# A change to a kernel

A Trainium2 kernel in Tile. Each change is traced through the code before it is run; then its result is given, and at the end why.

## The inputs

From the reference program:

~~~python
kernel_name = 'mk_gnn_resnorm_d1_gnn_r8_d3ed68'
~~~

The reference program's inputs, by name, type and shape:

~~~text
x: float32 [12500, 256]
src: int32 [212500]
dst: int32 [212500]
L0_gnn_W_gc: float32 [256, 256]
L0_gnn_b_gc: float32 [256]
L0_gnn_W_res: float32 [256, 256]
L0_gnn_b_res: float32 [256]
L0_gnn_Wg: float32 [256, 64]
L0_gnn_bg: float32 [64]
L0_gnn_w1: float32 [64, 256, 512]
L0_gnn_b1: float32 [64, 512]
L0_gnn_w2: float32 [64, 512, 256]
L0_gnn_b2: float32 [64, 256]
L0_gnn_gamma: float32 [256]
L0_gnn_beta: float32 [256]
~~~

## The kernel

This version passes the check below. Parts that the changes do not touch are left out, as marked.

~~~python
import heapq
from contextlib import ExitStack
import concourse.bass as bass
import concourse.tile as tile
from concourse import mybir
from concourse._compat import with_exitstack
F32 = mybir.dt.float32
F16 = mybir.dt.float16
BF16 = mybir.dt.bfloat16
I32 = mybir.dt.int32
U32 = mybir.dt.uint32
AF = mybir.ActivationFunctionType
ALU = mybir.AluOpType
AX = mybir.AxisListType
PSUM = bass.MemoryType.PSUM
DRAM = bass.MemoryType.DRAM
P = 128
N = 12500
D = 256
H = 512
E = 64
CAP = 1024
EPS = 1e-5
M = 212500
NT = (N + P - 1) // P
NP = NT * P
RAG = N - (NT - 1) * P
EP = 125
EC = M // EP
G = 25
GA = 8
GD = G - GA
KG = EC // G
CK = 4
SW = 78
SEG = -(-EC // SW)
RK = 8
GR = 12
HG = 27
HC = HG * GR
HE = HC * P
L = 1624
NL = -(-(M - HE) // L)
UG = HG + NL
MC = UG * GR
SKIP = L - GR * P
BITS = SKIP.bit_length()
LAST = M - HE - (NL - 1) * L
assert LAST <= GR * P
ROWS = MC - (GR - -(-LAST // P))
PA = 40
CA = PA * GR
PW = 14 * P
NPW = 2 * NP // PW
SL = 64
WAYS = 4
SUB = GR // WAYS
W = P // WAYS
UW = UG * WAYS
HW = HG * WAYS
L_PART = SUB * P + 64 // WAYS
LAST_ROWS = ROWS - (UG - 1) * GR
ORDER = [e % WAYS * SUB + e // WAYS for e in range(GR)]
ORDER_LAST = sorted(range(LAST_ROWS), key=lambda r: (r % SUB, r // SUB))
def row_of(c):
    g, e = divmod(c, GR)
    return (ORDER_LAST if g == UG - 1 else ORDER)[e]
NE = 104
EA, EARLY = 40, 20
EX = 16
ET = 56
NOWHERE = 2 * NP
BEHIND = (1 << 14) - 1
MARK = 256
SHIFT = 23
H_STEP = (SUB * P * N << 8) // M
L_STEP = (L * N << 8) // M
K_STEP = (L_PART * N << 8) // M
L_FROM = HE * N // M
D1 = D + 1
def center(g, k):
    if g < HG:
        return (H_STEP * (g * WAYS + k)) >> 8
    return L_FROM + ((L_STEP * (g - HG) + K_STEP * k) >> 8)
def first_node(g, k=0):
    return min(max(center(g, k) - SL, 0), N - W)
def last_node(g, k):
    return min(center(g, k) + SL, N - W)
TU = 16
TA = 56
NA = TA * P
ZR = NP - NA
TOKENS_A = [
    29, 28, 27, 25, 24, 23, 22, 22, 21, 20, 20, 19, 19, 19, 19, 19, 19, 18, 18, 18, 17, 17,
    16, 16, 15, 15, 15, 15, 14, 14, 14, 14, 14, 13, 13, 13, 13, 13, 12, 12, 12, 11, 11, 11,
    11, 11, 11, 10, 10, 10, 10, 10, 9, 9, 9, 8, 8, 8, 8, 8, 8, 7, 7, 7,
]
TOKENS_B = [
    24, 21, 20, 20, 18, 17, 17, 16, 16, 15, 15, 16, 15, 15, 15, 14, 14, 14, 13, 13, 13, 13,
    12, 12, 12, 11, 12, 11, 11, 11, 11, 11, 10, 11, 10, 9, 9, 9, 10, 9, 9, 8, 8, 8, 8, 8, 8,
    7, 7, 7, 7, 7, 7, 7, 7, 7, 7, 6, 6, 6, 6, 6, 5, 5,
]
ORDER_B = [p // 2 + p % 2 * (E // 2) for p in range(E)]
SIZES_B = [TOKENS_B[r] for r in ORDER_B]
MOST_A = TOKENS_A[0] * TU
assert MOST_A <= 4 * P
WIDE = 3
RPE = CAP // P
NSLOT = E * RPE
RPT = 4
NFAST = E * RPT
assert MOST_A <= RPT * P and TOKENS_B[0] * TU <= RPT * P
WROW = 2 * H + 4 * D + 4
OUTSIDE = 1000000.0
GROUPS = [(t, 7) for t in range(0, 91, 7)] + [(91, 6)]
UNITS = TA // 4
D2 = D + 2
LOADS = [(t, 8) for t in range(0, 96, 8)] + [(96, 1), (97, 1)]
NODES_B = [(t, 4) for t in range(TA, 96, 4)] + [(96, 1), (97, 1)]
DL = D + E
def pieces_of(sizes, most):
    parts = []
    for i, size in enumerate(sizes):
        tiles = -(-size * TU // P)
        k = -(-tiles // most)
        b = 0
        for j in range(k):
            m = (tiles - b + k - j - 1) // (k - j)
            parts.append((i, b, min(m * P, size * TU - b * P)))
            b += m
    return parts
@with_exitstack
def gnn_moe_kernel(
    ctx: ExitStack,
    tc: tile.TileContext,
    x: bass.AP,
    src: bass.AP,
    dst: bass.AP,
    w_gc: bass.AP,
    w_res: bass.AP,
    b_gc: bass.AP,
    b_res: bass.AP,
    wg: bass.AP,
    bg: bass.AP,
    wpack: bass.AP,
    b2: bass.AP,
    gamma: bass.AP,
    beta: bass.AP,
    out: bass.AP,
):
    nc = tc.nc
    V, S, T, GP = nc.vector, nc.scalar, nc.tensor, nc.gpsimd
    DVE, SP = mybir.EngineType.DVE, mybir.EngineType.SP
    EVERY = {
        mybir.EngineType.PE, DVE, mybir.EngineType.Activation, mybir.EngineType.Pool, SP,
    }
    dram = ctx.enter_context(tc.tile_pool(name="dram", bufs=1, space=DRAM))
    const = ctx.enter_context(tc.tile_pool(name="const", bufs=1))
    h_d = dram.tile([N, D], F32, name="h_d")
    xa_d = dram.tile([NA, D2], F32, name="xa_d")
    xb_d = dram.tile([N - NA, D2], F32, name="xb_d")
    xw_d = dram.tile([ZR, DL], F32, name="xw_d")
    oa_d = dram.tile([sum(TOKENS_A) * TU, D], F32, name="oa_d")
    og_d = dram.tile([E * CAP + P, D], F32, name="og_d")
    acc_d = dram.tile([1 + NPW, P, PW], F32, name="acc_d")
    z_d = dram.tile([2 * ZR + E * CAP, D], F32, name="z_d")
    def rows(t):
        return P if t < NT - 1 else RAG
    def whole(ap):
        return ap[: (NT - 1) * P].rearrange("(t p) d -> p t d", p=P)
    def part_of(ap, t0, n):
        if t0 < NT - 1:
            return whole(ap)[:, t0 : t0 + n]
        return ap[t0 * P : N].rearrange("(t p) d -> p t d", t=1)
    r_in = const.tile([P, NT], F32)
    d_in = const.tile([P, NT], F32)
    root = const.tile([P, NT], F32)
    d_out = const.tile([P, NT], F32)
    route = ctx.enter_context(tc.tile_pool(name="route", bufs=1))
    total = route.tile([P, E], F32)
    tables = route.tile([P, 2, 2, NSLOT], I32)
    snd = route.tile([P, NSLOT], BF16)
    total_a = route.tile([P, E], F32)
    slot_a = route.tile([P, NSLOT], I32)
    pos_a = route.tile([P, 2, TA], I32)
    ix_a = route.tile([P, 2, TA], F32)
    rk_a = route.tile([P, 2, TA], F32)
# ... lines 188 to 192 left out
    slot, sorted_ = tables[:, 0], tables[:, 1]
# ... lines 194 to 237 left out
        of = [(y[s * up : s * up + r, :n], slice(s * n, (s + 1) * n)) for s in range(sides)]
# ... lines 239 to 243 left out
    ps2 = sums.enter_context(tc.tile_pool(name="s_ps2", bufs=2, space=PSUM))
    ps1 = sums.enter_context(tc.tile_pool(name="s_ps1", bufs=1, space=PSUM))
# ... lines 246 to 249 left out
    tab = ps1.tile([P, NSLOT], F32, name="tab")
    banks = [ps1.tile([P, 4 * P], F32, name=f"bank{i}") for i in range(2)]
    p_banks = [ps1.tile([P, 4 * P], F32, name=f"p{i}") for i in range(2)]
    yp_a = ps1.tile([P, 2, D], F32, name="yp_a")
# ... lines 254 to 261 left out
    line = line_stack.enter_context(tc.tile_pool(name="line", bufs=1))
# ... lines 263 to 334 left out
    slots = const.tile([P, NSLOT], F16)
    GP.iota(
        slots, pattern=[[1, NSLOT]], base=0, channel_multiplier=0,
# ... lines 338 to 362 left out
    before = const.tile([P, P], BF16)
    V.tensor_scalar(before, diff, 0.0, None, op0=ALU.is_gt)
# ... lines 365 to 380 left out
    ix_b, rk_b = (
        v[:, : 2 * (NT - TA)].rearrange("p (k t) -> p k t", k=2) for v in (steps, wrap)
# ... lines 383 to 400 left out
    for k, to in enumerate((src_col, rel)):
        S.copy(f_cols[:, k, :full], g_cols[:, k, :full])
        S.copy(f_cols[:last_n, k, full], g_cols[:last_n, k, full])
        q = ps2.tile([P, 4 * P], F32, name="q")
# ... lines 405 to 431 left out
    def first_row(c, on=None):
# ... lines 433 to 462 left out
    V.scalar_tensor_tensor(key, dst_t, float(P), place, op0=ALU.mult, op1=ALU.add)
# ... lines 464 to 537 left out
    def spread_limits(v, t):
        q = ps2.tile([P, 4 * P], F32, name="q")[:, : v.stop - v.start]
# ... lines 540 to 551 left out
    n0_p = ps2.tile([P, 4 * P], F32, name="q")
# ... lines 553 to 668 left out
    def lend(n, dt, of=None):
# ... lines 670 to 784 left out
        by = 1 << bit
# ... lines 786 to 817 left out
    def give(name, t, k=0.5):
# ... lines 819 to 926 left out
    def turn(g, s, t):
        q = ps2.tile([P, 4 * P], F32, name="q")
# ... lines 929 to 954 left out
    def begin_nodes(t):
        ready = NT if added[0] == UG else first_node(added[0]) // P
        while begun[0] < NT:
# ... lines 958 to 961 left out
            at = max(t, started[0] + (3 * BETWEEN + 4 if begun[0] == TA else between))
# ... lines 963 to 969 left out
    def fetch(t0):
# ... lines 971 to 974 left out
        if t0 < TA:
# ... lines 976 to 984 left out
    def make(t0, t):
        n, r = (2, P) if t0 < NT - 2 else (1, rows(t0))
        u = (t0 - TA + 1) // 2
# ... lines 988 to 993 left out
        def turned(t):
            q = ps2.tile([P, 4 * P], F32, name="q").rearrange("p (i k n) -> p i k n", i=2, k=2)
# ... lines 996 to 1018 left out
    def nodes(t0, n, t):
# ... lines 1020 to 1022 left out
        early = t0 < TA
        v = {}
        def of(name, shape, dt=F32, bufs=None):
# ... lines 1026 to 1033 left out
        def turn_x(t):
            v["q"] = ps2.tile([P, 4 * P], F32, name="q")
# ... lines 1036 to 1081 left out
        def best(t):
# ... lines 1083 to 1087 left out
            if t0 >= TA:
# ... lines 1089 to 1113 left out
        def gates(t):
            e, y = v["less"][:r, :n], v["y"]
            V.tensor_scalar(y[:r, :n, D], e, -0.5, 0.5, op0=ALU.mult, op1=ALU.add)
            if t0 < TA:
# ... lines 1118 to 1141 left out
        def ranks(t):
# ... lines 1143 to 1153 left out
            if t0 + n == TA:
# ... lines 1155 to 1162 left out
        def codes(t):
# ... lines 1164 to 1181 left out
            of_t = slice(t0, t0 + n) if t0 < TA else slice(t0 - TA, t0 - TA + n)
            for to, of_ in zip((ix_a, rk_a) if t0 < TA else (ix_b, rk_b), (ix, rk)):
# ... lines 1184 to 1188 left out
            at = two.tile([P, NFAST], BF16, name="at", bufs=4)
# ... lines 1190 to 1202 left out
        def enter(i, k, at, vals, t):
            for m in range(2):
                T.matmul(
                    tab[:, :NFAST], vals[:r, m], at[:r],
                    start=t0 + i in (0, TA) and k + m == 0,
                    stop=t0 + i in (TA - 1, NT - 1) and k + m == 2,
                )
            if t0 + i == TA - 1 and k == 1:
                at_row(t + 2, pass_a)
        (scale if early else begin)(t)
    at = 0
# ... lines 1214 to 1254 left out
    def order_p(t):
        q = ps2.tile([P, 4 * P], F32, name="q")
# ... lines 1257 to 1300 left out
    def pass_a(t):
# ... lines 1302 to 1345 left out
        for a in range(0, TA, 4):
# ... lines 1347 to 1441 left out
        def turn_rows(q, k0, t):
            z = ps2.tile([P, 4 * P], F32, name="q")
# ... lines 1444 to 1594 left out
    def lay(j, which, t):
        v = l_out[which]
        q = ps2.tile([P, 4 * P], F32, name="q").rearrange("p (a b) -> p a b", b=P)
# ... lines 1598 to 1637 left out
        by = n0_b[:, HW:].rearrange("p (g k) -> p g k", k=WAYS)
# ... lines 1639 to 1659 left out
        V.tensor_single_scalar(junk, v, float(P), op=ALU.is_lt)
# ... lines 1661 to 1790 left out
        at = [(0, CA + 8), (0.24, CA + 96), (0.36, CA + 232), (1, 955)]
# ... lines 1792 to 1826 left out
    with tc.If(unfit > 0), ExitStack() as stack:
# ... lines 1828 to 1841 left out
        def everywhere(e, n):
# ... lines 1843 to 1859 left out
            with tc.For_i(0, NT, 1) as t:
# ... lines 1861 to 1863 left out
                p_c = ps2.tile([P, 4 * P], F32, name="q").rearrange("p (a b) -> p a b", b=P)
                for h in range(2):
                    T.matmul(
                        p_c[:, h], r_c[:, h * P : (h + 1) * P], o_c, start=True, stop=True
                    )
                T.matmul(p_c[:, 2, 0:1], o_c, ones_f[:, 0:1], start=True, stop=True)
                m = acc2[:, :, bass.ds(t * P, P)]
                V.tensor_add(m, p_c[:, 0:2], m)
                m = d_in[:, bass.ds(t, 1)]
                V.tensor_add(m, p_c[:, 2, 0:1], m)
        with tc.For_i(0, M // P * P, P) as e:
            everywhere(e, P)
        everywhere(M // P * P, M % P)
        V.tensor_scalar_max(d_in, d_in, 1.0)
        weight(r_in, d_in, a, b)
        V.tensor_mul(root, d_in, r_in)
        V.memset(rel, -1.0)
        nc.sync.dma_start(
            acc_d[1:].rearrange("a p f -> p a f"), acc.rearrange("p (a f) -> p a f", f=PW)
        )
    nodes_stack = sums.enter_context(ExitStack())
    two = nodes_stack.enter_context(tc.tile_pool(name="s_two", bufs=2))
    gps = [b[:, :DL] for b in banks]
    began_a = [False]
    pps = banks[0][:, DL : DL + 3 * E].rearrange("p (k e) -> p k e", e=E)
    def cleared(pieces):
        for i in pieces:
            _, u = nc.values_load_multi_w_load_instructions(
                unfit_i[0:1, 0:1],
                engines=[SP],
                min_val=0,
                max_val=1,
                skip_runtime_bounds_check_because="unfit_i is a comparison",
            )
            nc.sync.dma_start(
                piece(i), acc_d[bass.ds(u[0] * (i + 1), 1)].rearrange("a p f -> p (a f)")
            )
    with tc.manual_schedule(engines=EVERY):
        fetch(0)
        for i in range(4):
            at_row(
                CA + 4 + 20 * i if i < 3 else make_at(1) + 40,
                lambda t, i=i: cleared([3 + i, NPW - 4 + i]),
            )
        of = [*range(TA, NT - 2, 2), NT - 2, NT - 1]
        for i, t0 in enumerate(of):
            at_row(make_at(i / len(of)), lambda t, t0=t0: make(t0, t))
        nodes_go[0] = True
        begin_nodes(CA)
        go(CA, ROWS)
    nodes_stack.close()
    inner.close()
    phase = tc.manual_schedule(engines=EVERY)
    phase.__enter__()
    def places(tab, blocks, rank, to, held, second, node):
        n = E * blocks
        if rank is not None:
            V.tensor_tensor(
                held.rearrange("p (e b) -> p e b", b=blocks),
                rank.rearrange("p (e b) -> p e b", b=blocks),
                total_a[:, :, None].to_broadcast([P, E, blocks]), op=ALU.add,
            )
        V.scalar_tensor_tensor(held, held, CAP - 0.5, tab, op0=ALU.is_lt, op1=ALU.mult)
        V.tensor_single_scalar(second, held, P * (NT + 1) - 0.5, op=ALU.is_gt)
        V.scalar_tensor_tensor(node, second, float(-NP), held, op0=ALU.mult, op1=ALU.add)
        V.tensor_scalar(slot[:, 0, :n], node, float(-P - NA), 0.0, op0=ALU.add, op1=ALU.max)
        def ends():
            V.tensor_copy(snd[:, :n], second)
            V.scalar_tensor_tensor(to, held, 0.0, to, op0=ALU.is_equal, op1=ALU.mult)
            V.scalar_tensor_tensor(to, second, float(ZR), to, op0=ALU.mult, op1=ALU.add)
            V.tensor_tensor(slot[:, 1, :n], to, slot[:, 0, :n], op=ALU.add)
        return ends
    slots_b = places(
        tab[:, :NFAST], RPT, None, to_b,
        *(h1_a[0][:, k * NFAST : (k + 1) * NFAST] for k in range(3)),
    )
    sums.close()
    edge_stack.close()
    with ExitStack() as stack:
        wp = stack.enter_context(tc.tile_pool(name="w", bufs=3, reuse_waits="tile"))
        one = stack.enter_context(tc.tile_pool(name="x_one", bufs=1, reuse_waits="tile"))
        two = stack.enter_context(tc.tile_pool(name="x_two", bufs=2, reuse_waits="tile"))
        ps1 = stack.enter_context(tc.tile_pool(name="x_ps1", bufs=1, space=PSUM))
        ps2 = stack.enter_context(tc.tile_pool(name="x_ps2", bufs=2, space=PSUM))
        yp_b = ps1.tile([P, 2, D], F32, name="yp")
        outs_b = [0]
        two_outs = [one.tile([P, D], F32, name=f"yo{j}") for j in range(2)]
        REGS = 4
        def load(e, by=nc.sync):
            of_e = wpack[bass.ds(e, 1)].rearrange("a p f -> p (a f)")
            w1 = wp.tile([P, 2 * H], F32, name="w1")
            by.dma_start(w1, of_e[:, : 2 * H])
            b1 = wp.tile([P, 4], F32, name="b1")
            by.dma_start(b1, of_e[:, 2 * H + 4 * D :])
            return w1, b1
        def load_b(e, by=nc.sync):
            of_e = wpack[bass.ds(e, 1)].rearrange("a p f -> p (a f)")
            w2 = wp.tile([P, 4 * D], F32, name="w2")
            by.dma_start(w2, of_e[:, 2 * H : 2 * H + 4 * D])
            bb = wp.tile([P, D], F32, name="bb")
            by.dma_start(bb, b2[bass.ds(e, 1)].to_broadcast([P, D]))
            return w2, bb
        def gather(at, n, of=xb_d):
            xg = []
            for k in range(n):
                g = two.tile([P, D2], F32, name="xg", bufs=13)
                GP.indirect_dma_start(
                    out=g,
                    out_offset=None,
                    in_=of,
                    in_offset=bass.IndirectOffsetOnAxis(ap=at[:, k : k + 1], axis=0),
                )
                xg.append(g)
            return xg
        def turn(xg, m=None, up=0):
            n = len(xg)
            xtp = ps1.tile([P, 2, 4 * P], F32, name="xtp")
            for k in range(n):
                of = up if k == n - 1 else 0
                for c in range(2):
                    T.matmul(
                        xtp[:, c, k * P : (k + 1) * P], xg[k][:, c * P : (c + 1) * P],
                        idents[:, of : of + P], start=True, stop=True, is_transpose=True,
                    )
            xT = two.tile([P, 2, WIDE * P], F32, name="xT")
            m = m or n * P
            V.tensor_copy(xT[:, :, :m], xtp[:, :, :m])
            return xT
        def hidden(w1, b1, xT, m):
            w1 = w1.rearrange("p (c h) -> p c h", h=H)
            h1 = two.tile([P, 4, WIDE * P], F32, name="h1")
            per = 4 if m <= P else 2 if m <= 2 * P else 1
            for j0 in range(0, 4, per):
                if j0 == 2:
                    yield h1
                hp = ps2.tile([P, 4 * P], F32, name="hp", bufs=3)
                of = {
                    j: hp[:, (j - j0) * (4 * P // per) :][:, :m] for j in range(j0, j0 + per)
                }
                for j, v in of.items():
                    for c in range(2):
                        T.matmul(
                            v, w1[:, c, j * P : (j + 1) * P], xT[:, c, :m],
                            start=c == 0, stop=c == 1,
                        )
                for j, v in of.items():
                    S.activation(h1[:, j, :m], v, AF.Gelu, bias=b1[:, j : j + 1])
            yield h1
        def gates_of(xg, second):
            gate = two.tile([P, 4], F32, name="gate", bufs=4)
            for k, g in enumerate(xg):
                V.scalar_tensor_tensor(
                    gate[:, k : k + 1], second[k], g[:, D + 1 :], g[:, D : D + 1],
                    op0=ALU.mult, op1=ALU.add,
                )
            return gate
        def single(v, n):
            return [v[:, k : k + 1] for k in range(n)]
        def products(w2, bb, h1, m, onto=None):
            w2 = w2.rearrange("p (c d) -> p c d", d=D)
            for k in range(-(-m // P)):
                r = min(P, m - k * P)
                yp = yp_b[:, outs_b[0] % 2]
                outs_b[0] += 1
                ends = second_products(yp, h1[:, :, k * P : k * P + r], w2, r)
                if onto and (k + 1) * P >= m:
                    whole_, up = onto
                else:
                    whole_, up = two.tile([P, D], F32, name="yo", bufs=4), 0
                yo = whole_[up : up + r]
                for y, c in ends:
                    V.tensor_add(yo[:, c], y, bb[:r, c])
                yield k, up, r, whole_
        def outputs(w2, bb, at, gate, h1, m, between=None, onto=None):
            for k, up, r, yo in products(w2, bb, h1, m, onto):
                if k and between:
                    between()
                of = slice(up, up + r)
                V.tensor_scalar_mul(yo[of], yo[of], gate[of, k : k + 1])
                if onto and not up and (k + 1) * P >= m:
                    yield
                    continue
                st = GP.indirect_dma_start(
                    out=z_d,
                    out_offset=bass.IndirectOffsetOnAxis(ap=at[k][: up + r], axis=0),
                    in_=yo[: up + r],
                    in_offset=None,
                )
                tc.declare_no_dep(st.ins, group="z", reason="a row of its own for each output")
                tc.add_to_no_dep_group("z", st.ins)
                yield
        def brought(u):
            y = two.tile([P, 4, D2], F32, name="cy")
            nc.sync.dma_start(
                y, xa_d[bass.ds(u * 4 * P, 4 * P)].rearrange("(t p) d -> p t d", p=P)
            )
            return y
        def bring(at, i, k, of=oa_d):
            o = early_co.pop(0) if early_co else two.tile([P, D], F32, name="co", bufs=6)
            GP.indirect_dma_start(
                out=o,
                out_offset=None,
                in_=of,
                in_offset=bass.IndirectOffsetOnAxis(ap=at[:, k, i : i + 1], axis=0),
            )
            return o
        def add(y, o, i, k):
            V.scalar_tensor_tensor(
                y[:, i, :D], o, y[:, i, D + k : D + k + 1], y[:, i, :D],
                op0=ALU.mult, op1=ALU.add,
            )
        def turned_nodes(y, u, h):
            q = ps2.tile([P, 4 * P], F32, name="cq", bufs=2)
            for i in range(4):
                T.transpose(q[:, i * P : (i + 1) * P], y[:, i, h * P : (h + 1) * P], ident)
            to = acc2[:, h, bass.ds(u * 4 * P, 4 * P)]
            yield
            S.copy(to, q)
            yield
            V.bn_stats(stat[:, h, bass.ds(u, 1)].rearrange("p a b -> p (a b)"), to)
            yield
        parts = pieces_of(SIZES_B, WIDE)
        AHEAD = 3
        mate, lone = {}, [q for q, (_, _, m) in enumerate(parts) if 0 < m % P <= P // 2]
        while lone:
            q = lone.pop(0)
            if lone and lone[0] <= q + 2:
                mate[q] = lone.pop(0)
        mate_of = {v: k for k, v in mate.items()}
        shared, onto = {}, {}
        for j, (q, r) in enumerate(mate.items()):
            onto[q], onto[r] = ((two_outs[j % 2], up) for up in (0, P // 2))
        xg, given, given_b, regs, gate = {}, {}, {}, {}, {}
        snd_sorted = one.tile([P, NFAST + 4], F32)
        def columns_of(i):
            i -= i % REGS
            if ("dve", i // REGS) in regs:
                return
            _, regs["dve", i // REGS] = nc.values_load_multi_w_load_instructions(
                exp_b[0:1, 1, i : i + REGS],
                engines=[DVE],
                min_val=0,
                max_val=(E - 1) * RPT,
                skip_runtime_bounds_check_because="exp_b is an order of the experts",
            )
        def weights_of(q):
            if q >= len(parts) or parts[q][1]:
                return
            i = parts[q][0]
            if ("sp", i // REGS) not in regs:
                _, regs["sp", i // REGS] = nc.values_load_multi_w_load_instructions(
                    exp_b[0:1, 0, i // REGS * REGS : i // REGS * REGS + REGS],
                    engines=[SP],
                    min_val=0,
                    max_val=E - 1,
                    skip_runtime_bounds_check_because="exp_b is an order of the experts",
                )
            given[i] = load(regs["sp", i // REGS][i % REGS])
        def second_of(q):
            if q < len(parts) and not parts[q][1]:
                i = parts[q][0]
                given_b[i] = load_b(regs["sp", i // REGS][i % REGS])
        def tiles(q):
            return -(-parts[q][2] // P)
        def columns(q):
            i, b, m = parts[q]
            c = [i * RPT + b + k for k in range(tiles(q))]
            if q in mate_of:
                c[-1] = columns(mate_of[q])[-1]
            return c
        def up_column(to, of, q):
            i, b, m = parts[q]
            c = columns(q)[-1]
            V.tensor_copy(
                to[P // 2 :, c : c + 1],
                of[: P // 2, bass.ds(regs["dve", i // REGS][i % REGS], RPT)][
                    :, b + tiles(q) - 1 : b + tiles(q)
                ],
            )
        def rows_of(q):
            i, b, m = parts[q]
            if b == 0:
                columns_of(i)
                c = regs["dve", i // REGS][i % REGS]
                V.tensor_copy(
                    sorted_[:, 0, i * RPT : (i + 1) * RPT], slot[:, 0, bass.ds(c, RPT)]
                )
            if q in mate:
                columns_of(parts[mate[q]][0])
                up_column(sorted_[:, 0], slot[:, 0], mate[q])
            xg[q] = []
            return [
                lambda c=c: xg[q].extend(gather(sorted_[:, 0, c : c + 1], 1))
                for c in columns(q)[: tiles(q) - (q in mate_of)]
            ]
        def ends_of(q):
# ... lines 2160 to 2167 left out
                up_column(sorted_[:, 1], slot[:, 1], q)
                up_column(snd_sorted, snd, q)
        def turned(q):
            i, b, m = parts[q]
            g = xg.pop(q)
            if q in mate_of:
                g.append(shared.pop(q))
            if q in mate:
                shared[mate[q]] = g[-1]
            gate[q] = gates_of(g, [snd_sorted[:, c : c + 1] for c in columns(q)])
            return turn(g, m, P // 2 * (q in mate_of))
        AT_ONCE, BEFORE, BY_PART, TURNS = len(early_co), 17, 6, 2
        nodes_a = [(t, k) for t in range(TA) for k in range(2)]
        first_co = AT_ONCE // BY_PART
        per = (len(nodes_a) - AT_ONCE) / (len(parts) - 13 - first_co)
        def begun_by(q):
            return max(0, int((q - first_co) * per))
        ys, brought_, to_turn = {}, [], []
        def bring_next():
            t, k = nodes_a.pop(0)
            u, i = divmod(t, 4)
            o = bring(pos_a[:, :, u * 4 : u * 4 + 4], i, k)
            brought_.append((o, u, i, k))
        def bring_nodes():
            for _, u, _, _ in brought_[: BY_PART + 2]:
                if u not in ys and (u < 2 or (u - 2, 1) in went):
                    ys[u] = brought(u)
        def add_next(n):
            for _ in range(n):
                if brought_[0][1] not in ys:
                    return
                o, u, i, k = brought_.pop(0)
                add(ys[u], o, i, k)
                if (i, k) == (3, 1):
                    to_turn.extend([(u, 0), (u, 1)])
        went = set()
        def turn_next():
            u, h = to_turn.pop(0)
            went.add((u, h))
            in_turn.append(turned_nodes(ys[u], u, h))
            next(in_turn[-1])
        in_turn = []
        def next_steps():
            for v in in_turn[:]:
                if next(v, 0) == 0:
                    in_turn.remove(v)
        gathers = []
        def next_gather():
            if gathers:
                gathers.pop(0)()
            else:
                GP.memset(one.tile([1, 1], F32, name="between"), 0.0)
        _, first = nc.values_load_multi_w_load_instructions(
            exp_b[0:1, 0, :REGS],
            engines=[mybir.EngineType.Activation],
            min_val=0,
            max_val=E - 1,
            skip_runtime_bounds_check_because="exp_b is an order of the experts",
        )
        assert all(parts[q][:2] == (q, 0) for q in range(AHEAD))
        for q in range(AHEAD):
            given[q] = load(first[q], S)
            given_b[q] = load_b(first[q], S)
        for _ in range(BEFORE):
            bring_next()
        for u in range(2):
            ys[u] = brought(u)
        for q in range(AHEAD):
            for f in rows_of(q):
                f()
            if q == 1:
                for _ in range(AT_ONCE - BEFORE):
                    bring_next()
        slots_b()
        for q in range(AHEAD):
            ends_of(q)
        for v in two_outs:
            V.memset(v, 0.0)
        xT = turned(0)
        V.scalar_tensor_tensor(
            of_b["junk"], total[:E], 1.0, ident[:E, :E], op0=ALU.mult, op1=ALU.mult,
            accum_out=of_b["cnt"],
        )
        sizes_p = ps2.tile([P, 4 * P], F32, name="cq", bufs=2)[:1, :E]
        T.matmul(sizes_p, of_b["cnt"], of_b["perm"], start=True, stop=True)
        V.tensor_tensor(of_b["more"], sizes_p, room[:, 1], op=ALU.is_gt)
        V.tensor_reduce(over_b, of_b["more"], axis=AX.X, op=ALU.add)
        V.tensor_add(over_n, over_a, over_b)
        begun, older, last = 0, 0, None
        for q in range(len(parts) + 1):
            more = q < len(parts)
            landed = min(BY_PART, len(brought_) - begun - older)
            n_last = -(-parts[q - 1][2] // P) if q else 0
            if more:
                i, b, m = parts[q]
                halves = hidden(*given[i], xT, m)
                h1 = next(halves)
            add_next(landed)
            if q + AHEAD < len(parts):
                gathers += rows_of(q + AHEAD)
                ends_of(q + AHEAD)
            older = begun
            begun = min(len(nodes_a), begun_by(q + 1) - begun_by(q)) * more
            gathers += [bring_next] * begun
            for _ in range(max(1, len(gathers) + 1 - n_last)):
                next_gather()
            if q + 1 < len(parts):
                xT = turned(q + 1)
            for k in range(n_last // 2):
                next(last)
            if more:
                next(halves, None)
                next_steps()
            for k in range(n_last // 2, n_last):
                next(last)
            weights_of(q + AHEAD)
            if q:
                second_of(q + AHEAD - 1)
            if more:
                last = outputs(
                    *given_b[i], [sorted_[:, 1, c : c + 1] for c in columns(q)], gate.pop(q),
                    h1, m, next_gather, onto.get(q),
                )
            for _ in to_turn[:TURNS]:
                turn_next()
            bring_nodes()
        add_next(len(brought_))
        assert not nodes_a and not brought_
        next_steps()
        while to_turn:
            turn_next()
            next_steps()
        next_steps()
        next_steps()
        phase.__exit__(None, None, None)
        def all_places():
            lent = [wp.tile([P, 2 * H], F32, name="w1") for _ in range(2)]
            lent += [wp.tile([P, 2 * H], F32, name="w2") for _ in range(2)]
            rank, to, held, second, node, tab = (
                lent[k // 2][:, k % 2 * NSLOT : (k % 2 + 1) * NSLOT] for k in range(6)
            )
            at = lent[3][:, : NSLOT // 2].bitcast(BF16)
            vals = lent[3][:, NSLOT // 2 : NSLOT // 2 + P].bitcast(BF16).rearrange(
                "p (m n) -> p m n", m=2
            )
            small = lent[3][:, NSLOT // 2 + P : NSLOT]
            blk, lo, code = (small[:, k : k + 1] for k in range(3))
            rk_i = small[:, 3:4].bitcast(I32)
            value = lent[3][:, NSLOT : NSLOT + 2 * NT].rearrange("p (k t) -> p k t", k=2)
            GP.iota(
                value, pattern=[[P * NT, 2], [P, NT]], base=P, channel_multiplier=0,
                allow_small_or_imprecise_dtypes=True,
            )
            GP.iota(
                rank, pattern=[[0, E], [P, RPE]], base=0, channel_multiplier=1,
                allow_small_or_imprecise_dtypes=True,
            )
            GP.iota(
                to, pattern=[[CAP, E], [P, RPE]], base=2 * ZR, channel_multiplier=1,
                allow_small_or_imprecise_dtypes=True,
            )
            for first, last, ix_of, rk_of in ((0, TA, ix_a, rk_a), (TA, NT, ix_b, rk_b)):
                V.memset(tab, 0.0)
                with tc.For_i(0, last - first, 1) as t:
                    p = ps2.tile([P, 4 * P], F32, name="hp", bufs=3)
                    for k in range(2):
                        ix, rk = (v[:, k, bass.ds(t, 1)] for v in (ix_of, rk_of))
# ... lines 2335 to 2366 left out
        with tc.If(nc.values_load(over_n[0:1, 0:1]) > 0):
# ... lines 2368 to 2370 left out
                at = two.tile([P, RPE], I32, name="at")
# ... lines 2372 to 2379 left out
            late_a = one.tile([P, 2, TA], F32)
# ... lines 2381 to 2396 left out
            for a in range(2 * (NT - TA)):
# ... lines 2398 to 2410 left out
    with ExitStack() as stack:
# ... lines 2412 to 2416 left out
        ps1 = stack.enter_context(tc.tile_pool(name="f_ps1", bufs=1, space=PSUM))
        ps2 = stack.enter_context(tc.tile_pool(name="f_ps2", bufs=5, space=PSUM))
# ... lines 2419 to 2427 left out
        for t0, n in NODES_B:
            r = rows(t0)
            zt = zq.tile([P, 2, 4, D], F32, name="zt")
            for k in range(2):
                nc.sync.dma_start(zt[:r, k, :n], z4[:r, k, t0 - TA : t0 - TA + n])
# ... lines 2433 to 2441 left out
            for h in range(2):
                q = ps2.tile([P, 4, P], F32, name="q")
# ... lines 2444 to 2501 left out
        q = ps2.tile([P, 4, P], F32, name="q")
# ... lines 2503 to 2507 left out
        for g, units in enumerate(sets):
# ... lines 2509 to 2517 left out
            for u in units:
# ... lines 2519 to 2534 left out
                for i in range(0, n, 2):
                    k = min(2, n - i)
                    q = ps2.tile([P, 4, P], F32, name="q")
# ... lines 2538 to 2653 left out
~~~

## The check

Each version is built for the chip and then run in the instruction-level simulator with its race detector on. The run must end, and the outputs must be finite and agree with the reference within bounds. A version can fail by a data race, a semaphore race, a deadlock, NaN or inf, wrong values, a read of memory that it has not written, or a refusal by the build. The simulator fills memory that was never written with NaN and refuses most reads of bytes that still belong to an earlier tile. Tile gives a tile its slot at its first write; tiles of one tag take their slots in the order in which the code first writes them, while other ready work may be reordered; a deadlock over slots is found when the kernel is built.

## Change 1, to the kernel above

~~~diff
--- before.py
+++ after.py
@@ -1945,7 +1945,7 @@
         two = stack.enter_context(tc.tile_pool(name="x_two", bufs=2, reuse_waits="tile"))
         ps1 = stack.enter_context(tc.tile_pool(name="x_ps1", bufs=1, space=PSUM))
         ps2 = stack.enter_context(tc.tile_pool(name="x_ps2", bufs=2, space=PSUM))
-        yp_b = ps1.tile([P, 2, D], F32, name="yp")
+        yp_b = ps1.tile([P, 4, D], F32, name="yp")
         outs_b = [0]
         two_outs = [one.tile([P, D], F32, name=f"yo{j}") for j in range(2)]
         REGS = 4
@@ -2023,7 +2023,7 @@
             w2 = w2.rearrange("p (c d) -> p c d", d=D)
             for k in range(-(-m // P)):
                 r = min(P, m - k * P)
-                yp = yp_b[:, outs_b[0] % 2]
+                yp = yp_b[:, outs_b[0] % 4]
                 outs_b[0] += 1
                 ends = second_products(yp, h1[:, :, k * P : k * P + r], w2, r)
                 if onto and (k + 1) * P >= m:
@@ -2073,7 +2073,7 @@
                 op0=ALU.mult, op1=ALU.add,
             )
         def turned_nodes(y, u, h):
-            q = ps2.tile([P, 4 * P], F32, name="cq", bufs=2)
+            q = ps2.tile([P, 4 * P], F32, name="cq", bufs=1)
             for i in range(4):
                 T.transpose(q[:, i * P : (i + 1) * P], y[:, i, h * P : (h + 1) * P], ident)
             to = acc2[:, h, bass.ds(u * 4 * P, 4 * P)]
@@ -2248,7 +2248,7 @@
             of_b["junk"], total[:E], 1.0, ident[:E, :E], op0=ALU.mult, op1=ALU.mult,
             accum_out=of_b["cnt"],
         )
-        sizes_p = ps2.tile([P, 4 * P], F32, name="cq", bufs=2)[:1, :E]
+        sizes_p = ps2.tile([P, 4 * P], F32, name="cq", bufs=1)[:1, :E]
         T.matmul(sizes_p, of_b["cnt"], of_b["perm"], start=True, stop=True)
         V.tensor_tensor(of_b["more"], sizes_p, room[:, 1], op=ALU.is_gt)
         V.tensor_reduce(over_b, of_b["more"], axis=AX.X, op=ALU.add)
~~~

### Trace

1. The diff by hunks.
 - `yp_b`: the `x_ps1` tile `yp` goes from [P,2,D] to [P,4,D] F32.
 - `products`: the index becomes `outs_b[0] % 4`, so it rotates over four slices of `yp`.
 - `turned_nodes`: PSUM tag `cq` goes from `bufs=2` to `bufs=1`.
 - `sizes_p`: same tag, same change.

2. PSUM space. Before: `yp` 2*256*4 = 2048 B, 1 bank; `xtp` 2*512*4 = 4096 B, 2 banks; `hp` 3 banks; `cq` 2 banks; total 8. After: `yp` 4096 B, 2 banks; `xtp` 2; `hp` 3; `cq` 1; total 8. The Trainium skill's PSUM page gives 8 banks of 2 KiB per partition, so the printed tags fit exactly. Left-out lines after the expert loop might name other tags; that is not decided here.

3. Does any `yp` slice cross a bank? Slice k starts at byte k*1024: 0, 1024, 2048, 3072. Each is 1024 B long, so slices 0 and 1 lie in the first bank and 2 and 3 in the second. The body of `second_products` is left out, but it receives a view of the same shape [P, D]. The sharing is still two slices to a bank, and the accumulations are issued by PE in the order of `products`.

4. Is a `yp` slice overwritten before it is read? Output 0 uses slice 0, output 3 slice 3, output 4 slice 0 again. The reader is `V.tensor_add(yo[:, c], y, bb[:r, c])`, emitted before the next `yield`, so it precedes output 4's matmuls by four outputs. The tile's tracked dependencies order the two, and the distance has grown from two. This closes.

5. `sizes_p` with one `cq` slot. Writer: `T.matmul(sizes_p, ...)`. Reader: `V.tensor_tensor(of_b["more"], sizes_p, ...)`. Both are emitted before the loop over q, so the slot is free before the first `turned_nodes` tile without needing any later instruction.

6. `turned_nodes` with one slot. Up to its first `yield` it writes `q` with four `T.transpose`. Only the second `next` emits `S.copy(to, q)`, the sole reader. How many generators are started before a copy is emitted? `TURNS` is 2, and the loop is `for _ in to_turn[:TURNS]: turn_next()`. `add_next` does `to_turn.extend([(u, 0), (u, 1)])`, so both halves arrive together and both start back to back.

7. First trip where it happens. `for _ in range(BEFORE): bring_next()` with BEFORE 17 puts at least 17 entries in `brought_`. At q=0 `landed` is at most BY_PART = 6: `begun` and `older` are 0, so it is 6, and six adds are emitted. At q=1 at least 11 of the initial entries remain, and newly begun ones are subtracted, so six more go. The eighth entry is t=3, k=1, which is `(i, k) == (3, 1)`, and `ys[0]` was set before the loop. At the end of q=1 `to_turn` is [(0,0),(0,1)] and both are started.

8. PE order there: four transposes into q0, then four into q1. With one slot, q1's first write must wait for q0's release, which needs `S.copy` of q0. That copy comes from `next_steps()` in trip q=2, after `h1 = next(halves)`.

9. What stands before that copy on ScalarE? `next(halves)` emits the matmuls into `hp` and then `S.activation(h1[:, j, :m], v, AF.Gelu, ...)`. With `per` 4 all four activations come first, with `per` 2 two, with `per` 1 two before the `j0 == 2` yield. Every case has at least one Gelu ahead of the copy, and it needs part 2's hidden matmuls, which PE has after q1's transposes.

10. Can the engines reorder out of this? The loop runs inside `phase = tc.manual_schedule(engines=EVERY)`, with PE and Activation in `EVERY`, closed only by `phase.__exit__` after the loop. Its code is not printed; its name and the hand-staged generators indicate that each listed engine keeps the written order. The cycle is then: q1 transposes wait for the q0 copy; the copy stands behind part 2's Gelu; the Gelu waits for part 2's matmuls; those stand behind the q1 transposes. If the scheduler could hoist the copy, the cycle would vanish; that is the remaining doubt.

11. With two slots the cycle is absent: q1 has its own bank, and trip q+1 emits both copies before the next pair is started. The tail `while to_turn: turn_next(); next_steps()` starts one at a time and would suit one slot; the main loop meets the trouble first.

12. Weighing. The wider `yp` is sound and the banks sum to 8. The one-slot `cq` closes a PE and ScalarE cycle from q=1 to q=2 in the written order, independent of timing. The forecast is a deadlock over the `cq` slot, found when the kernel is built.

Verdict before the run: it deadlocks (chance of passing: 6 in 100).

### Result

The version deadlocked.

~~~text
DeadlockException: Deadlock detected!
Tile cq_24401 (needed by I-24402, InstMatmult from kernel.py::2078) is waiting for a slot of tag 'cq' (without tag= or offset=, a tile's tag is its name) of pool 'x_ps2' (bufs=1); all of that tag's slots are held by cq_24396.
Tile cy_24406 (needed by I-24407, InstDMACopy from kernel.py::2057) is waiting for a slot of tag 'cy' (without tag= or offset=, a tile's tag is its name) of pool 'x_two' (bufs=2); all of that tag's slots are held by cy_24120, cy_24122.
If the tiles on a line above must be live at the same time, raise bufs= for their tag or give some of them another tag.
  line 2650, in kernel: with tile.TileContext(nc) as tc:
~~~

## Trying a fix

Steps 6 to 10 found this fault: `cq_24401`, first written at line 2078, is the second half's tile, and the one slot is held by `cq_24396`. `cy_24406` is `brought(2)`, stuck behind those transposes. A repair can write the first half's copy before the second half's transposes.

~~~diff
--- before.py
+++ after.py
@@ -2290,4 +2290,5 @@
                 )
             for _ in to_turn[:TURNS]:
+                next_steps()
                 turn_next()
             bring_nodes()
~~~

Each `turn_next()` in the loop now follows a `next_steps()`, so the earlier half has its `S.copy` written, behind only Gelus whose matmuls are already issued, before the slot is wanted again. The tail already steps between turns. Pairs still start in the same trip, so `ys`, `co` and `cy` keep their schedule. Some `bn_stats` move one half trip earlier, after their copies. The remaining risk is left-out code that relies on PSUM placement or on the old order. Chance of passing: 88 in 100.

The patched version passed the check.

The run confirms that the copy written between the two turns frees the slot in time, and the four-slice `yp` now ran to correct outputs; the patched version was not run on a chip. The patch cures the fault for the check. With the one slot that the patch keeps, the second half's transposes wait for the first half's copy. The forecast's "one half trip earlier" holds only for a second half whose next trip opens another pair; a first half's `bn_stats` moves a whole trip earlier. A second `cq` slot would also end the wait, but by the printed tags the widened `yp` leaves no bank for it.

## Why change 1 failed

Under a fixed written order, opening a tile before the last reader of the slot's holder is written deadlocks where that reader stands, on its engine, behind work that waits for the new tile's writer or for what is written after that writer on its engine. Here the reader is the first half's `S.copy`, and the work ahead of it is the next part's Gelus, whose matmuls PE has after the second half's transposes. The message names the two tiles and the one slot; the rest comes from the emission order in the expert loop. Before the change, `bufs=2` matched `TURNS` = 2, and the next trip's `next_steps()` wrote both copies before another pair opened.

On a chip. The build stops while the instructions are being ordered, so no program exists and nothing reaches a chip.

The trace in hindsight. The verdict was right. Steps 6, 7 and 10 decided it. Step 9 places the copy too early: `next_steps()` comes after the second call, `next(halves, None)`, so all four Gelu activations precede the copy for `per` 2 and `per` 1 as well, not two. The cycle is unchanged by this. Step 7 holds given that `AT_ONCE` leaves at least six brought entries unbegun at q=1. Step 10 rested on a guess about `manual_schedule`; the deadlock bears out that the copy was not hoisted. Step 3 rested on the left-out `second_products`, and the sum in step 2 on the printed tags alone; the patched version, which keeps the four slices and the one-slot `cq`, passed and bears both out for the check. The trace did not mention the `cy` wait, which follows from the same stall.

To carry over. When `bufs` of a tag is lowered in code whose order is fixed by hand, count how many tiles of the tag are written before the first one's last reader is emitted. If they outnumber the slots, check whether anything ahead of that reader on its engine waits for the later tile's writer or for work behind it. Writing the last reader before the next tile opens is a cure that keeps the lower count.
